# A change to a kernel

A Trainium2 kernel in raw Bass. Each change is traced through the code before it is run; then its result is given, and at the end why.

## The inputs

The reference program's inputs, by name, type and shape:

~~~text
L0_attn_x: float32 [4, 512, 256]
L0_attn_W_q: float32 [256, 256]
L0_attn_W_k: float32 [256, 256]
L0_attn_W_v: float32 [256, 256]
L0_attn_W_o: float32 [256, 256]
L0_ffn_Wr: float32 [256, 12]
L0_ffn_br: float32 [12]
L0_ffn_w1: float32 [12, 256, 640]
L0_ffn_b1: float32 [12, 640]
L0_ffn_w2: float32 [12, 640, 256]
L0_ffn_b2: float32 [12, 256]
L0_ffn_Wp1: float32 [256, 128]
L0_ffn_bp1: float32 [128]
L0_ffn_Wp2: float32 [128, 1]
L0_ffn_bp2: float32 [1]
L1_attn_kv_k: float32 [32, 128, 256]
L1_attn_kv_v: float32 [32, 128, 256]
L1_attn_Wq: float32 [256, 256]
L1_attn_Wo: float32 [256, 256]
L1_ffn_gate_w: float32 [8, 256]
L1_ffn_w_gate: float32 [8, 256, 176]
L1_ffn_w_up: float32 [8, 256, 176]
L1_ffn_w_down: float32 [8, 176, 256]
L1_ffn_shgate_w: float32 [256]
L1_ffn_shw_gate: float32 [256, 352]
L1_ffn_shw_up: float32 [256, 352]
L1_ffn_shw_down: float32 [352, 256]
~~~

## The kernel

This version passes the check below. Parts that the changes do not touch are left out, as marked.

~~~python
from contextlib import ExitStack
import concourse.bass as bass
from concourse import mybir
F32 = mybir.dt.float32
F32R = mybir.dt.float32r
BF16 = mybir.dt.bfloat16
U32 = mybir.dt.uint32
I32 = mybir.dt.int32
ACT = mybir.ActivationFunctionType
ALU = mybir.AluOpType
X = mybir.AxisListType.X
P = 128
D = 256
KD = D // P
NB = 4
S = 512
NT = NB * S // P
TB = S // P
EPS = 1e-5
E0, TOP0, I0 = 12, 3, 640
NI = I0 // P
HEADS, DH = 16, 16
KEYS = 4096
NKT = KEYS // P
HG = 4
NG = HEADS // HG
PARTS = 3
SIDE = 6
ROWS = SIDE * DH + PARTS
Q_PART = [0, 1, 2, 0, 1, 0]
K_PART = [0, 0, 0, 1, 1, 2]
VC = DH + 1
E1, TOP1, H1, HS1 = 8, 2, 176, 352
W1C = E1 * H1 + HS1
NSL = W1C // HS1
ND = -(-W1C // P)
DR = W1C - (ND - 1) * P
def build(nc, a, out):
    with ExitStack() as ctx:
        l2 = ctx.enter_context(ExitStack())
        def sb(name, shape, dt=F32, stack=ctx, side=None):
            return stack.enter_context(nc.sbuf_tensor(name, shape, dt, side=side))
        def sem(name):
            return ctx.enter_context(nc.semaphore(name))
        ps = ctx.enter_context(nc.psum_tensor("banks", [P, 8, 512], F32))
        kparts = nc.dram_tensor("key_parts", [PARTS, D, KEYS], BF16, kind="Internal").ap()
        qparts = nc.dram_tensor("query_parts", [PARTS, D, NB * S], BF16, kind="Internal").ap()
        x = sb("x", [P, NT, D])
        ident = sb("ident", [P, P])
        xn = sb("xn", [P, TB, D])
        xnT = sb("xnT", [P, KD, S])
# ... lines 52 to 59 left out
        step = sem("vector_step")
        def sems(names):
            return [sem(n) for n in names.split()]
        def clear(*used):
            with nc.Block() as block:
                @block.gpsimd
                def _(pool):
                    for s in used:
                        pool.sem_clear(s)
        class Chain:
            def __init__(self, dve):
                self.dve, self.n = dve, 0
            def __call__(self, ins):
                ins.then_inc(step, 1)
                self.n += 1
            def wait(self):
                self.dve.wait_ge(step, self.n)
        def f32(t):
            return t.bitcast(F32)
        class Lane:
            def __init__(self, tag, bank, xn, xnT, stack):
                self.bank, self.xn, self.xnT = bank, xn, xnT
                self.stats = sb("stats" + tag, [P, TB, 6], F32, stack)
                self.meanvar = sb("meanvar" + tag, [P, TB, 2], F32, stack)
                self.vareps = sb("vareps" + tag, [P, TB], F32, stack)
# ... lines 85 to 91 stand in the diff
            for t in range(TB):
# ... lines 93 to 104 stand in the diff
        def norm_scalar(act, n, L):
            act.wait_ge(L.turned, n + 1)
            for k in range(KD):
                nc.scalar.copy(L.xnT[:, k, :], ps[:, L.bank + k, :]).then_inc(L.taken, 1)
        def norm_tensor(pe, n, L):
            for t in range(TB):
                pe.wait_ge(L.norm_done, TB * n + t + 1)
                for k in range(KD):
                    last = nc.tensor.transpose(ps[:, L.bank + k, t * P:(t + 1) * P], L.xn[:, t, k * P:(k + 1) * P], ident[:])
            last.then_inc(L.turned, 1)
        main = Lane("", 0, xn, xnT, ctx)
        def choice_buffers(stack, nt):
            shapes = dict(z=[nt, E0], ez=[nt, E0], zmax=[nt], zsum=[nt], zrec=[nt], probs=[nt, E0], top=[nt, 8], topi=[nt, 8],
# ... lines 118 to 143 stand in the diff
            ch(nc.vector.tensor_copy(topf[:, 0:nt], topi[:, 0:nt]))
            ch.wait()
            for k in range(ntop):
                ch(nc.vector.tensor_tensor(hit[:, k, 0:nt, 0:ne], iota[:, 0:ne].unsqueeze(1).to_broadcast([P, nt, ne]),
                                           topf[:, 0:nt, k:k + 1].to_broadcast([P, nt, ne]), ALU.is_equal))
        with ExitStack() as l0:
# ... lines 150 to 171 left out
            def split_expert(eng, ops, i, done, before):
# ... lines 173 to 175 left out
                ops.tensor_tensor(w1l[i][:], w1f[:], f32(w1h[i][:]), ALU.subtract).then_inc(done, 1)
                ops.tensor_tensor(w2l[i][:], w2f[:], f32(w2h[i][:]), ALU.subtract).then_inc(done, 1)
            first_split = sem("first_split")
            with nc.Block() as block:
# ... lines 180 to 195 left out
                def _(pool):
                    nc.gpsimd.memset(ident[:], 0.0).then_inc(setup_done, 1)
                    pool.wait_ge(setup_done, 1)
                    nc.gpsimd.affine_select(out=ident[:], in_=ident[:], compare_op=ALU.not_equal, fill=1.0, base=0,
                                            pattern=[[-1, P]], channel_multiplier=1).then_inc(setup_done, 1)
# ... lines 201 to 209 left out
            with ExitStack() as at:
                scale = float(D) ** -0.5
# ... lines 212 to 229 left out
                with nc.Fori(0, NB // 2) as b2i:
                    def rows_of(c):
                        return lambda t: x[:, bass.ds(2 * TB * b2i + TB * c + t, 1), :].rearrange("p o d -> p (o d)")
                    with nc.Block() as block:
# ... lines 234 to 327 left out
                        def _(act):
                            for L in lanes:
                                norm_scalar(act, 0, L)
                            for L in lanes:
                                for m in range(KD):
                                    act.wait_ge(L.q_mm, m + 1)
                                    nc.scalar.activation(L.qT[:, m, :], ps[:, L.bank + 2 + m, :], ACT.Copy,
                                                         scale=scale).then_inc(L.q_taken, 1)
# ... lines 336 to 351 left out
                        def _(dve):
# ... lines 353 to 371 left out
                            for c, L in enumerate(lanes):
                                rows = rows_of(c)
                                dve.wait_ge(L.rrec_done, 1)
                                for i in range(TB):
                                    dve.wait_ge(L.proj_mm, i // 2 + 1)
                                    nc.vector.scalar_tensor_tensor(out=rows(i), in0=ps[:, L.bank + 2 + i // 2, (i % 2) * D:(i % 2 + 1) * D],
                                                                   scalar=L.rrec[:, i:i + 1], in1=rows(i),
                                                                   op0=ALU.mult, op1=ALU.add).then_inc(L.x_done, 1)
# ... lines 380 to 386 left out
                    clear(*[s for L in lanes for s in L.norm_sems + L.attn_sems])
            with ExitStack() as ex:
                hf = sb("hf", [P, 2, S], F32, ex)
                hh, hl = ([sb(f"h{n}{i}", [P, NI, S], F32R, ex) for i in range(2)] for n in "hl")
# ... lines 391 to 402 left out
                second_in, chosen_ready, z_ready, ez_ready, count_mm, cw_done, cw_turned, cw_taken, bias_mm = sems(
                    "second_in chosen_ready z_ready ez_ready count_mm cw_done cw_turned cw_taken bias_mm")
                with nc.Block() as block:
# ... lines 406 to 410 left out
                    def _(pe):
# ... lines 412 to 421 left out
                        for t in range(NT):
                            mm = nc.tensor.matmul(ps[:, t // 2, (t % 2) * D:(t % 2 + 1) * D], cwT[:, t * P:(t + 1) * P], b2[:],
                                                  start=True, stop=True)
                            if t % 2:
                                mm.then_inc(bias_mm, 1)
# ... lines 427 to 433 stand in the diff
                        ch(nc.vector.tensor_reduce(tsum[:], etop[:], X, ALU.add))
                        ch.wait()
                        ch(nc.vector.reciprocal(trec[:], tsum[:]))
                        ch.wait()
                        ch(nc.vector.tensor_tensor(wtop[:], etop[:], trec[:].unsqueeze(2).to_broadcast([P, NT, TOP0]), ALU.mult))
                        ch.wait()
                        for k in range(TOP0):
                            ch(nc.vector.tensor_tensor(whit[:, k], hit[:, k], wtop[:, :, k:k + 1].to_broadcast([P, NT, E0]), ALU.mult))
                        ch.wait()
                        for c0, src in ((0, whit), (E0, hit)):
                            ch(nc.vector.tensor_tensor(src[:, 0], src[:, 0], src[:, 1], ALU.add))
                            ch.wait()
                            nc.vector.tensor_tensor(chosen[:, :, c0:c0 + E0], src[:, 0], src[:, 2], ALU.add).then_inc(chosen_ready, 1)
                        dve.wait_ge(count_mm, 1)
                        ch(nc.vector.tensor_scalar(cnt[:], ps[:, 0, E0:2 * E0], 1.0, None, ALU.max))
                        ch.wait()
                        ch(nc.vector.reciprocal(crec[:], cnt[:]))
                        ch.wait()
                        ch(nc.vector.tensor_tensor(we[:], crec[:], ps[:, 0, 0:E0], ALU.mult))
                        ch.wait()
                        nc.vector.tensor_tensor(cw[:], chosen[:, :, E0:2 * E0], we[:].unsqueeze(1).to_broadcast([P, NT, E0]),
                                                ALU.mult).then_inc(cw_done, 1)
# ... lines 456 to 459 left out
                    def _(act):
                        act.wait_ge(z_ready, 1)
                        nc.scalar.activation(ez[:], z[:], ACT.Exp).then_inc(ez_ready, 1)
                        act.wait_ge(z_ready, 2)
                        nc.scalar.activation(etop[:], dtop[:], ACT.Exp).then_inc(ez_ready, 1)
                        for c in range(4):
                            act.wait_ge(cw_turned, c + 1)
                            nc.scalar.copy(cwT[:, c * S:(c + 1) * S], ps[0:E0, 1 + c, :]).then_inc(cw_taken, 1)
# ... lines 468 to 471 left out
                weights_in, weights_split, hidden_mm, out_mm, relu_done, parts_done, high_done, sum_done, keys_in, keys_out, key_parts = \
                    pair_sems = sems("weights_in weights_split hidden_mm out_mm relu_done parts_done high_done sum_done "
                                     "keys_in keys_out key_parts")
                STEPS = 2 * NB
                def three(out, ah, al, bh, bl, first, last):
                    nc.tensor.matmul(out, ah, bh, start=first, stop=False)
                    nc.tensor.matmul(out, ah, bl, start=False, stop=False)
                    return nc.tensor.matmul(out, al, bh, start=False, stop=last)
# ... lines 480 to 640 left out
        with ExitStack() as l1:
# ... lines 642 to 815 left out
            wdf = sb("wdf", [P, ND, D], F32, l2, "right")
# ... lines 817 to 835 left out
            def run_scores(g, last):
# ... lines 837 to 840 left out
                with nc.Block() as block:
# ... lines 842 to 933 left out
                    def _(act):
                        nc.scalar.copy(vcur[:, :, :, 0:DH], vnext[:].rearrange("p t (h d) -> p t h d", h=HG)).then_inc(values_moved, 1)
                        for n in range(NB * NKT * HG):
# ... lines 937 to 940 left out
                            nc.scalar.activation(pring[:, n % (2 * HG), :], ps[:, n % 3, :], ACT.Exp,
                                                 scale=float(DH) ** -0.5).then_inc(exp_done, 1)
                    @block.vector
                    def _(dve):
# ... lines 945 to 948 left out
                        def unit(kind, i, u):
                            nonlocal units
                            base = 3 + 2 * (units % 2)
                            dve.wait_ge(unit_mm, units + 1)
                            if kind == "max":
                                max_reduce(u, base).then_inc(unit_taken, 1)
# ... lines 955 to 957 left out
                            elif kind == "turn_max":
                                src = ps[0:HG * TB, base, 0:P]
                                if nth(i) > 1:
                                    dve.wait_ge(rows_in, 16 * PARTS * (nth(i) - 1))
                                for s in range(PARTS):
                                    part = nc.vector.tensor_copy(mrow[:, s, :], src)
                                    if s < PARTS - 1:
                                        ch(part)
                                        ch.wait()
# ... lines 967 to 970 left out
                                        else:
                                            ch(w)
                                            ch.wait()
                                        src = mres[:]
                                part.then_inc(rows_ready, 1)
                            else:
                                view = ps[:, base, :].rearrange("p (t h c) -> p t h c", t=TB, h=HG)
                                ch(nc.vector.reciprocal(orec[:], view[:, :, :, DH]))
                                ch.wait()
                                dst = acc[:, TB * i:TB * (i + 1), bass.ds(g * HG * DH, HG * DH)].rearrange(
# ... lines 981 to 999 left out
                        take_sums(NB - 1)
                        unit(*tail)
            with nc.Fori(0, NG - 1) as g:
                run_scores(g, False)
                clear(step, v_loaded, *q_loaded, *maxima_sems, *group_sems)
# ... lines 1005 to 1032 stand in the diff
                        if first:
# ... lines 1034 to 1040 stand in the diff
                    @block.gpsimd
                    def _(pool):
                        if front:
# ... lines 1044 to 1105 stand in the diff
                            elif n in (2, 3):
                                for t in range(2 * (n - 2), 2 * (n - 2) + 2):
                                    for k in range(KD):
                                        mm = nc.tensor.matmul(ps[:, 7, (t % 2) * D:(t % 2 + 1) * D], aT[:, k, t * P:(t + 1) * P],
                                                              wot[:, k, :], start=(k == 0), stop=(k == KD - 1))
                            elif n in (4, 5):
# ... lines 1112 to 1323 stand in the diff
    import concourse.bacc as _bacc
    from concourse import mybir as _mybir
    from concourse.bass_utils import run_bass_kernel_spmd as _run
    n = {k: _np.asarray(v) for k, v in inputs.items()}
    arrays = {k: n[k] for k in ("L0_attn_W_q", "L0_attn_W_k", "L0_attn_W_v", "L0_attn_W_o", "L0_ffn_Wr", "L0_ffn_br",
                                "L0_ffn_w1", "L0_ffn_w2", "L0_ffn_b2", "L0_ffn_Wp1", "L0_ffn_bp1", "L0_ffn_Wp2",
                                "L0_ffn_bp2")}
    arrays["x"] = n["L0_attn_x"].reshape(NB * S, D)
# ... lines 1332 to 1350 left out
~~~

## The check

Each version is built for the chip and then run in the instruction-level simulator with its race detector on. The run must end, and the outputs must be finite and agree with the reference within bounds. A version can fail by a data race, a semaphore race, a deadlock, NaN or inf, wrong values, a read of memory that it has not written, or a refusal by the build. The simulator fills memory that was never written with NaN and refuses most reads of bytes that still belong to an earlier tile. The race detector takes semaphore waits and drains, with what follows from them, as order. Queue order serves between TensorE's matmuls and transposes, except in the row-tile case below; on another engine it does not order a compute instruction's write after an earlier compute instruction's read, whatever the distance. It also counts as data races, when nothing orders them, two engines on one PSUM bank and 32-partition quadrant, reads included; two matmuls from different row tiles of one tiling mode into one bank and quadrant; and two Pool instructions in which different Q7 cores both read or both write the same 16 partitions, the cores being counted from each operand's start partition. A wait on an engine's compute instruction covers its earlier compute instructions. Most reads of SBUF or PSUM bytes last written under another tensor's name are refused, padding included.

## Change 1, to the kernel above

~~~diff
--- before.py
+++ after.py
@@ -85,7 +85,7 @@
                 self.rstd = sb("rstd" + tag, [P, TB], F32, stack)
                 self.stats_done, self.aggr_done, self.var_done, self.rstd_done, self.norm_done, self.turned, self.taken = self.norm_sems = (
                     [sem(n + tag) for n in ("ln_stats", "ln_aggr", "ln_var", "ln_rstd", "ln_norm", "ln_turned", "ln_taken")])
-        def norm_vector(dve, n, rows, L):
+        def norm_stats(dve, n, rows, L):
             for t in range(TB):
                 nc.vector.bn_stats(L.stats[:, t, :], rows(t)).then_inc(L.stats_done, 1)
             dve.wait_ge(L.stats_done, TB * (n + 1))
@@ -93,12 +93,16 @@
                 nc.vector.bn_aggr(L.meanvar[:, t, :], L.stats[:, t, :]).then_inc(L.aggr_done, 1)
             dve.wait_ge(L.aggr_done, TB * (n + 1))
             nc.vector.tensor_scalar(L.vareps[:], L.meanvar[:, :, 1], EPS, None, ALU.add).then_inc(L.var_done, 1)
+        def norm_apply(dve, n, rows, L):
             dve.wait_ge(L.rstd_done, n + 1)
             if n:
                 dve.wait_ge(L.turned, n)
             for t in range(TB):
                 nc.vector.tensor_scalar(L.xn[:, t, :], rows(t), L.meanvar[:, t, 0:1], L.rstd[:, t:t + 1],
                                         ALU.subtract, ALU.mult).then_inc(L.norm_done, 1)
+        def norm_vector(dve, n, rows, L):
+            norm_stats(dve, n, rows, L)
+            norm_apply(dve, n, rows, L)
         def norm_pool(pool, n, L):
             pool.wait_ge(L.var_done, n + 1)
             nc.gpsimd.tensor_tensor(L.rstd[:], L.vareps[:], mhalf[:], ALU.pow).then_inc(L.rstd_done, 1)
@@ -118,26 +122,26 @@
                           topf=[nt, 8], dtop=[nt, TOP0], etop=[nt, TOP0], tsum=[nt], trec=[nt], wtop=[nt, TOP0],
                           hit=[TOP0, nt, E0], whit=[TOP0, nt, E0])
             return [sb(f"{n}_{nt}", [P] + sh, U32 if n == "topi" else F32, stack) for n, sh in shapes.items()]
-        def choose(dve, ch, nt, ne, ntop, z_ready, ez_ready):
-            def tiles(t):
-                return t[:, 0:nt, 0:ne]
-            def spread(t):
-                return t[:, 0:nt].unsqueeze(2).to_broadcast([P, nt, ne])
+        def spread(t, nt, ne):
+            return t[:, 0:nt].unsqueeze(2).to_broadcast([P, nt, ne])
+        def choose_start(ch, nt, ne, z_ready):
             if ch.n:
                 ch.wait()
-            ch(nc.vector.tensor_reduce(zmax[:, 0:nt], tiles(z), X, ALU.max))
+            ch(nc.vector.tensor_reduce(zmax[:, 0:nt], z[:, 0:nt, 0:ne], X, ALU.max))
             ch.wait()
-            nc.vector.tensor_tensor(tiles(z), tiles(z), spread(zmax), ALU.subtract).then_inc(z_ready, 1)
+            nc.vector.tensor_tensor(z[:, 0:nt, 0:ne], z[:, 0:nt, 0:ne], spread(zmax, nt, ne), ALU.subtract).then_inc(z_ready, 1)
+        def choose_top(dve, ch, nt, ne, ez_ready):
             dve.wait_ge(ez_ready, 1)
-            ch(nc.vector.tensor_reduce(zsum[:, 0:nt], tiles(ez), X, ALU.add))
+            ch(nc.vector.tensor_reduce(zsum[:, 0:nt], ez[:, 0:nt, 0:ne], X, ALU.add))
             ch.wait()
             ch(nc.vector.reciprocal(zrec[:, 0:nt], zsum[:, 0:nt]))
             ch.wait()
-            ch(nc.vector.tensor_tensor(tiles(probs), tiles(ez), spread(zrec), ALU.mult))
+            ch(nc.vector.tensor_tensor(probs[:, 0:nt, 0:ne], ez[:, 0:nt, 0:ne], spread(zrec, nt, ne), ALU.mult))
             ch.wait()
             for i in range(nt):
                 ch(nc.vector.max(top[:, i, :], probs[:, i, 0:ne]))
             ch.wait()
+        def choose_hits(ch, nt, ne, ntop):
             for i in range(nt):
                 ch(nc.vector.max_index(topi[:, i, :], top[:, i, :], probs[:, i, 0:ne]))
             ch.wait()
@@ -427,7 +431,9 @@
                     @block.vector
                     def _(dve):
                         ch = Chain(dve)
-                        choose(dve, ch, NT, E0, TOP0, z_ready, ez_ready)
+                        choose_start(ch, NT, E0, z_ready)
+                        choose_top(dve, ch, NT, E0, ez_ready)
+                        choose_hits(ch, NT, E0, TOP0)
                         nc.vector.tensor_tensor(dtop[:], top[:, :, 0:TOP0], top[:, :, 0:1].to_broadcast([P, NT, TOP0]),
                                                 ALU.subtract).then_inc(z_ready, 1)
                         dve.wait_ge(ez_ready, 2)
@@ -1005,28 +1011,34 @@
             run_scores(NG - 1, True)
             clear(step)
         with ExitStack() as l3:
+            CR = PARTS * (E1 + 1)
             wgate = sb("wgate", [P, KD, E1 + 1], F32, l3)
             (z, ez, zmax, zsum, zrec, probs, top, topi, topf, dtop, etop, tsum, trec, wtop, hit, whit) = choice_buffers(l3, TB)
             wgh, wgl, wuh, wul = (sb(n, [P, KD, W1C], F32R, l3) for n in ("wgh", "wgl", "wuh", "wul"))
             wdh, wdl = (sb(n, [P, ND, D], F32R, l3) for n in ("wdh", "wdl"))
             xh2, xl2 = ([sb(f"x{n}2{i}", [P, KD, S], F32R, l3) for i in range(2)] for n in "hl")
-            comb = [sb(f"comb{i}", [P, TB, E1 + 1], F32, l3) for i in range(2)]
+            combT = [sb(f"combT{i}", [CR, S], BF16, l3) for i in range(2)]
+            owner = sb("owner", [CR, W1C], BF16, l3)
+            comb = sb("comb", [P, TB, E1 + 1], F32, l3)
+            cparts = sb("cparts", [P, TB, E1 + 1, PARTS], BF16, l3)
+            cpartsf = sb("cpartsf", [P, TB, CR], F32, l3)
             ab = sb("ab", [P, TB, D], F32, l3)
             aT = sb("aT", [P, KD, S], F32, l3)
             zs = sb("zs", [P, TB], F32, l3)
             ezs = sb("ezs", [P, TB], F32, l3)
-            NTB = -(-ND // 4)
-            gate_in, wd_split, stored = sems("gate_in wd_split stored")
-            (f_turned, f_taken, f_res, gate_mm, h_turned, down_mm, silu_done, gated_done, low_done, ab_done, x_moved, y_done,
-             high_taken, last_row_free, z_ready1, ez_ready1) = trip_sems = sems(
-                "front_turned front_taken front_x gate_mm h_turned down_mm silu_done gated_done low_done ab_done x_moved y_done "
-                "high_taken last_row_free z_ready1 ez_ready1")
+            gate_in, wd_split, owner_set = sems("gate_in wd_split owner_set")
+            (front_mm, front_taken, front_x, ab_done, z_ready1, ez_ready1, moved, gate_mm, bcast_mm, silu_done, m1_done, m2_done,
+             high_done, low_done, down_mm, y_done, stored) = trip_sems = sems(
+                "front_mm front_taken front_x ab_done z_ready1 ez_ready1 moved gate_mm bcast_mm silu_done m1_done m2_done "
+                "high_taken low_taken down_mm y_done stored")
+            RING = 3
+            PE_FRONT = {0: 0, 1: 1, 2: 2, 3: 3, 6: 4, 7: 5, 8: 6, 12: 7}
             def trip(b, ffn, front, first):
                 nb = b + 1
                 rows_n = lambda t: x[:, bass.ds(TB * nb + t, 1), :].rearrange("p o d -> p (o d)")
-                rows_b = lambda t: x[:, bass.ds(TB * b + t, 1), :].rearrange("p o d -> p (o d)")
                 if first:
                     rows_n = lambda t: x[:, t, :]
+                height = lambda c: P if c < ND - 1 else DR
                 with nc.Block() as block:
                     @block.sync
                     def _(sp):
@@ -1034,7 +1046,7 @@
                             sp.dma_start(wgate[:], a["gateT"].rearrange("(k p) e -> p k e", p=P)).then_inc(gate_in, 16)
                             sp.wait_ge(gate_in, 16)
                         if ffn:
-                            sp.wait_ge(y_done, TB)
+                            sp.wait_ge(y_done, 2)
                             sp.dma_start(out.rearrange("(t p) d -> p t d", p=P)[:, bass.ds(TB * b, TB), :], yout[:]
                                          ).then_inc(stored, 16)
                             sp.wait_ge(stored, 16)
@@ -1044,62 +1056,55 @@
                             src = acc[:, 0:TB, :] if first else acc[:, bass.ds(TB * nb, TB), :]
                             nc.gpsimd.tensor_copy(ab[:], src).then_inc(ab_done, 1)
                             norm_pool(pool, 0, main)
-                            if first:
-                                nc.gpsimd.tensor_copy(wdh[:, 0:ND - 1], wdf[:, 0:ND - 1]).then_inc(wd_split, 1)
-                                pool.wait_ge(wd_split, 1)
-                                nc.gpsimd.tensor_copy(wdh[0:DR, ND - 1], wdf[0:DR, ND - 1]).then_inc(wd_split, 1)
-                                pool.wait_ge(wd_split, 2)
-                                nc.gpsimd.tensor_tensor(wdl[:, 0:ND - 1], wdf[:, 0:ND - 1], f32(wdh[:, 0:ND - 1]),
-                                                        ALU.subtract).then_inc(wd_split, 1)
-                                pool.wait_ge(wd_split, 3)
-                                nc.gpsimd.tensor_tensor(wdl[0:DR, ND - 1], wdf[0:DR, ND - 1], f32(wdh[0:DR, ND - 1]),
-                                                        ALU.subtract)
+                        if first:
+                            routed = owner[:, 0:E1 * H1].rearrange("r (e h) -> r e h", e=E1)
+                            nc.gpsimd.memset(owner[:], 1.0).then_inc(owner_set, 1)
+                            pool.wait_ge(owner_set, 1)
+                            nc.gpsimd.affine_select(out=routed, in_=routed, compare_op=ALU.is_ge, fill=0.0, base=0,
+                                                    pattern=[[-PARTS, E1], [0, H1]], channel_multiplier=1).then_inc(owner_set, 1)
+                            nc.gpsimd.affine_select(out=owner[:, E1 * H1:W1C], in_=owner[:, E1 * H1:W1C], compare_op=ALU.is_ge,
+                                                    fill=0.0, base=-PARTS * E1, pattern=[[0, HS1]],
+                                                    channel_multiplier=1).then_inc(owner_set, 1)
+                            pool.wait_ge(owner_set, 3)
+                            nc.gpsimd.affine_select(out=routed, in_=routed, compare_op=ALU.is_ge, fill=0.0, base=PARTS - 1,
+                                                    pattern=[[PARTS, E1], [0, H1]], channel_multiplier=-1).then_inc(owner_set, 1)
+                            pool.wait_ge(wd_split, 2)
+                            nc.gpsimd.tensor_tensor(wdl[:, 0:ND - 1], wdf[:, 0:ND - 1], f32(wdh[:, 0:ND - 1]), ALU.subtract)
+                            nc.gpsimd.tensor_tensor(wdl[0:DR, ND - 1], wdf[0:DR, ND - 1], f32(wdh[0:DR, ND - 1]), ALU.subtract)
                     @block.tensor
                     def _(pe):
                         def three(out_, ah, al, bh, bl, begin, end):
                             nc.tensor.matmul(out_, ah, bh, start=begin, stop=False)
                             nc.tensor.matmul(out_, ah, bl, start=False, stop=False)
                             return nc.tensor.matmul(out_, al, bh, start=False, stop=end)
-                        def gate_up(i):
-                            if i == 0:
-                                pe.wait_ge(x_moved, 2)
-                            for s in range(NSL):
-                                n = NSL * i + s
-                                if n >= 2:
-                                    pe.wait_ge(gated_done, n - 1)
-                                for wh, wl, bank in ((wgh, wgl, 0), (wuh, wul, 1)):
-                                    for k in range(KD):
-                                        tok, col = slice(i * P, (i + 1) * P), slice(s * HS1, (s + 1) * HS1)
-                                        mm = three(ps[:, 2 * (n % 2) + bank, 0:HS1], xh2[0][:, k, tok], xl2[0][:, k, tok],
-                                                   wh[:, k, col], wl[:, k, col], k == 0, k == KD - 1)
+                        def gate_up(c):
+                            r = height(c)
+                            if c >= 2:
+                                pe.wait_ge(m1_done, c - 1)
+                            for wh, wl, bank in ((wgh, wgl, 0), (wuh, wul, 2)):
+                                for k in range(KD):
+                                    col = slice(c * P, c * P + r)
+                                    mm = three(ps[0:r, bank + c % 2, :], wh[:, k, col], wl[:, k, col], xh2[0][:, k, :],
+                                               xl2[0][:, k, :], k == 0, k == KD - 1)
                                 mm.then_inc(gate_mm, 1)
-                        def turn(i):
-                            pe.wait_ge(gated_done, NSL * (i + 1))
-                            for q in range(NTB):
-                                n = NTB * i + q
-                                if n >= 2:
-                                    pe.wait_ge(low_done, n - 1)
-                                for c in range(4 * q, min(ND, 4 * q + 4)):
-                                    r = P if c < ND - 1 else DR
-                                    mm = nc.tensor.transpose(ps[0:r, 4 + n % 2, (c % 4) * P:(c % 4 + 1) * P],
-                                                             h[:, i % 2, c * P:c * P + r], ident[:])
-                                mm.then_inc(h_turned, 1)
-                        def down(i):
-                            pe.wait_ge(low_done, NTB * (i + 1))
-                            if i:
-                                pe.wait_ge(y_done, i)
-                            for c in range(ND):
-                                r = P if c < ND - 1 else DR
-                                mm = three(ps[:, 6, 0:D], hTh[0:r, i % 2, c, :], hTl[0:r, i % 2, c, :], wdh[0:r, c, :],
-                                           wdl[0:r, c, :], c == 0, c == ND - 1)
+                        def weights(c):
+                            if c:
+                                pe.wait_ge(m2_done, c)
+                            nc.tensor.matmul(ps[0:height(c), 4, :], owner[:, c * P:c * P + height(c)], combT[0][:],
+                                             start=True, stop=True).then_inc(bcast_mm, 1)
+                        def down(c):
+                            r = height(c)
+                            pe.wait_ge(low_done, c + 1)
+                            for t in range(TB):
+                                tok = slice(t * P, (t + 1) * P)
+                                mm = three(ps[:, 5 + t // 2, (t % 2) * D:(t % 2 + 1) * D], hh[0:r, c % RING, tok], hl[0:r, c % RING, tok],
+                                           wdh[0:r, c, :], wdl[0:r, c, :], c == 0 and t % 2 == 0, c == ND - 1)
                             mm.then_inc(down_mm, 1)
                         def front_step(n):
-                            if not front:
-                                return
                             if n == 0:
                                 pe.wait_ge(ab_done, 1)
                             else:
-                                pe.wait_ge(f_taken, n)
+                                pe.wait_ge(front_taken, n)
                             if n in (0, 1):
                                 for t in range(TB):
                                     mm = nc.tensor.transpose(ps[:, 7, t * P:(t + 1) * P], ab[:, t, n * P:(n + 1) * P], ident[:])
@@ -1112,212 +1117,199 @@
                                 pe.wait_ge(main.norm_done, TB)
                                 for t in range(TB):
                                     mm = nc.tensor.transpose(ps[:, 7, t * P:(t + 1) * P], xn[:, t, (n - 4) * P:(n - 3) * P], ident[:])
-                            else:
+                            elif n == 6:
                                 if first:
                                     pe.wait_ge(gate_in, 16)
                                 for t in range(TB):
                                     for k in range(KD):
                                         mm = nc.tensor.matmul(ps[:, 7, t * 16:t * 16 + E1 + 1], xnT[:, k, t * P:(t + 1) * P],
                                                               wgate[:, k, :], start=(k == 0), stop=(k == KD - 1))
-                            mm.then_inc(f_turned, 1)
+                            else:
+                                for t in range(TB):
+                                    mm = nc.tensor.transpose(ps[0:CR, 7, t * P:(t + 1) * P], cpartsf[:, t, :], ident[:])
+                            mm.then_inc(front_mm, 1)
                         if not ffn:
-                            for n in range(7):
+                            for n in range(8):
                                 front_step(n)
                             return
-                        gate_up(0)
-                        front_step(0)
-                        gate_up(1)
-                        front_step(1)
-                        turn(0)
-                        down(0)
-                        front_step(2)
-                        gate_up(2)
-                        front_step(3)
-                        turn(1)
-                        down(1)
-                        gate_up(3)
-                        front_step(4)
-                        turn(2)
-                        front_step(5)
-                        down(2)
-                        front_step(6)
-                        turn(3)
-                        down(3)
+                        pe.wait_ge(moved, 3)
+                        for c in range(ND):
+                            gate_up(c)
+                            weights(c)
+                            if front and c in PE_FRONT:
+                                front_step(PE_FRONT[c])
+                            if c >= 2:
+                                down(c - 2)
+                        down(ND - 2)
+                        down(ND - 1)
                     @block.scalar
                     def _(act):
-                        def silu(i):
-                            for s in range(NSL):
-                                n = NSL * i + s
-                                act.wait_ge(gate_mm, n + 1)
-                                if n >= 2:
-                                    act.wait_ge(gated_done, n - 1)
-                                nc.scalar.activation(sg[:, n % 2, :], ps[:, 2 * (n % 2), 0:HS1], ACT.Silu).then_inc(silu_done, 1)
-                        def take(i):
-                            for q in range(NTB):
-                                n = NTB * i + q
-                                act.wait_ge(h_turned, n + 1)
-                                if i >= 2 and q == 0:
-                                    act.wait_ge(down_mm, i - 1)
-                                full = min(ND - 1, 4 * q + 4) - 4 * q
-                                cp = nc.scalar.copy(hTh[:, i % 2, 4 * q:4 * q + full, :], ps[:, 4 + n % 2, 0:full * P])
-                                if 4 * q + 4 >= ND:
-                                    cp.then_inc(last_row_free, 1)
-                                    cp = nc.scalar.copy(hTh[0:DR, i % 2, ND - 1, :], ps[0:DR, 4 + n % 2, full * P:(full + 1) * P])
-                                cp.then_inc(high_taken, 1)
-                        def front_take(n):
-                            if not front:
-                                return
-                            act.wait_ge(f_turned, n + 1)
-                            dst = (aT, aT, None, None, xnT, xnT)[n]
-                            nc.scalar.copy(dst[:, n % 2, :], ps[:, 7, :]).then_inc(f_taken, 1)
-                        if not ffn:
-                            front_take(0)
-                            front_take(1)
-                            front_take(4)
-                            front_take(5)
+                        def silu(c):
+                            act.wait_ge(gate_mm, 2 * c + 1)
+                            if c >= 2:
+                                act.wait_ge(m1_done, c - 1)
+                            r = height(c)
+                            nc.scalar.activation(sg[0:r, c % 2, :], ps[0:r, c % 2, :], ACT.Silu).then_inc(silu_done, 1)
+                        def high(c):
+                            act.wait_ge(m2_done, c + 1)
+                            if c >= RING:
+                                act.wait_ge(down_mm, c - RING + 1)
+                            r = height(c)
+                            nc.scalar.copy(hh[0:r, c % RING, :], hf[0:r, c % 2, :]).then_inc(high_done, 1)
+                        def take(n):
+                            act.wait_ge(front_mm, n + 1)
+                            dst = {0: aT, 1: aT, 4: xnT, 5: xnT}.get(n)
+                            if n == 7:
+                                nc.scalar.copy(combT[1][:], ps[0:CR, 7, :]).then_inc(front_taken, 1)
+                            else:
+                                nc.scalar.copy(dst[:, n % 2, :], ps[:, 7, :]).then_inc(front_taken, 1)
+                        def exps():
                             act.wait_ge(z_ready1, 1)
                             nc.scalar.activation(ez[:, 0:TB, 0:E1], z[:, 0:TB, 0:E1], ACT.Exp).then_inc(ez_ready1, 1)
                             nc.scalar.activation(ezs[:], zs[:], ACT.Exp, scale=-1.0).then_inc(ez_ready1, 1)
+                        if not ffn:
+                            take(0)
+                            take(1)
+                            nc.scalar.copy(wdh[:, 0:ND - 1], wdf[:, 0:ND - 1]).then_inc(wd_split, 1)
+                            nc.scalar.copy(wdh[0:DR, ND - 1], wdf[0:DR, ND - 1]).then_inc(wd_split, 1)
+                            nc.scalar.copy(wgh[:], wgf[:]).then_inc(wd_split, 1)
+                            nc.scalar.copy(wuh[:], wuf[:]).then_inc(wd_split, 1)
+                            take(4)
+                            take(5)
+                            exps()
+                            take(7)
                             return
-                        silu(0)
-                        front_take(0)
-                        silu(1)
-                        front_take(1)
-                        take(0)
-                        silu(2)
-                        take(1)
-                        silu(3)
-                        front_take(4)
-                        take(2)
-                        front_take(5)
-                        if front:
-                            act.wait_ge(z_ready1, 1)
-                            nc.scalar.activation(ez[:, 0:TB, 0:E1], z[:, 0:TB, 0:E1], ACT.Exp).then_inc(ez_ready1, 1)
-                            nc.scalar.activation(ezs[:], zs[:], ACT.Exp, scale=-1.0).then_inc(ez_ready1, 1)
-                        take(3)
+                        nc.scalar.copy(xl2[0][:], f32(xl2[1][:])).then_inc(moved, 1)
+                        for c in range(ND):
+                            silu(c)
+                            if c:
+                                high(c - 1)
+                            n = PE_FRONT.get(c)
+                            if front and n in (0, 1, 4, 5, 7):
+                                take(n)
+                            if front and n == 6:
+                                exps()
+                        high(ND - 1)
                     @block.vector
                     def _(dve):
                         ch = Chain(dve)
-                        def gated(i):
-                            if i >= 2:
-                                dve.wait_ge(h_turned, NTB * (i - 1))
-                            for s in range(NSL):
-                                n = NSL * i + s
-                                dve.wait_ge(silu_done, n + 1)
-                                parts = 2 if s < NSL - 1 else 1
-                                w = HS1 // parts
-                                for e in range(parts):
-                                    ins = nc.vector.scalar_tensor_tensor(
-                                        out=h[:, i % 2, s * HS1 + e * w:s * HS1 + (e + 1) * w],
-                                        in0=sg[:, n % 2, e * w:(e + 1) * w], scalar=comb[0][:, i, 2 * s + e:2 * s + e + 1],
-                                        in1=ps[:, 2 * (n % 2) + 1, e * w:(e + 1) * w], op0=ALU.mult, op1=ALU.mult)
-                                ins.then_inc(gated_done, 1)
-                        def low(i):
-                            for q in range(NTB):
-                                n = NTB * i + q
-                                dve.wait_ge(high_taken, n + 1)
-                                if i >= 2 and q == 0:
-                                    dve.wait_ge(down_mm, i - 1)
-                                full = min(ND - 1, 4 * q + 4) - 4 * q
-                                if 4 * q + 4 >= ND:
-                                    dve.wait_ge(last_row_free, i + 1)
-                                    nc.vector.tensor_tensor(hTl[0:DR, i % 2, ND - 1, :], ps[0:DR, 4 + n % 2, full * P:(full + 1) * P],
-                                                            f32(hTh[0:DR, i % 2, ND - 1, :]), ALU.subtract)
-                                nc.vector.tensor_tensor(hTl[:, i % 2, 4 * q:4 * q + full, :].rearrange("p c t -> p (c t)"),
-                                                        ps[:, 4 + n % 2, 0:full * P],
-                                                        f32(hTh[:, i % 2, 4 * q:4 * q + full, :]).rearrange("p c t -> p (c t)"),
-                                                        ALU.subtract).then_inc(low_done, 1)
-                        def result(i):
-                            dve.wait_ge(down_mm, i + 1)
-                            nc.vector.tensor_tensor(yout[:, i, :], rows_b(i), ps[:, 6, 0:D], ALU.add).then_inc(y_done, 1)
+                        def gated(c):
+                            r = height(c)
+                            dve.wait_ge(silu_done, c + 1)
+                            dve.wait_ge(gate_mm, 2 * c + 2)
+                            nc.vector.tensor_tensor(hm[0:r, :], sg[0:r, c % 2, :], ps[0:r, 2 + c % 2, :], ALU.mult).then_inc(m1_done, 1)
+                            dve.wait_ge(m1_done, c + 1)
+                            dve.wait_ge(bcast_mm, c + 1)
+                            nc.vector.tensor_tensor(hf[0:r, c % 2, :], hm[0:r, :], ps[0:r, 4, :], ALU.mult).then_inc(m2_done, 1)
+                        def low(c):
+                            r = height(c)
+                            dve.wait_ge(high_done, c + 1)
+                            nc.vector.tensor_tensor(hl[0:r, c % RING, :], hf[0:r, c % 2, :], f32(hh[0:r, c % RING, :]),
+                                                    ALU.subtract).then_inc(low_done, 1)
                         def add_projection(n):
-                            if not front:
-                                return
-                            dve.wait_ge(f_turned, n + 1)
+                            dve.wait_ge(front_mm, n + 1)
                             for t in range(2 * (n - 2), 2 * (n - 2) + 2):
                                 w = nc.vector.tensor_tensor(rows_n(t), rows_n(t), ps[:, 7, (t % 2) * D:(t % 2 + 1) * D], ALU.add)
                                 if t % 2 == 0:
-                                    w.then_inc(f_res, 1)
-                            w.then_inc(f_taken, 1)
-                        def norm_next():
-                            if not front:
-                                return
-                            dve.wait_ge(f_res, 2)
-                            dve.wait_ge(f_taken, 4)
-                            norm_vector(dve, 0, rows_n, main)
+                                    w.then_inc(front_x, 1)
+                            w.then_inc(front_taken, 1)
+                        def next_stats():
+                            dve.wait_ge(front_x, 2)
+                            dve.wait_ge(front_taken, 4)
+                            norm_stats(dve, 0, rows_n, main)
                         def next_parts():
-                            if not front:
-                                return
-                            dve.wait_ge(f_taken, 6)
+                            dve.wait_ge(front_taken, 6)
                             ch(nc.vector.tensor_copy(xh2[1][:], xnT[:]))
                             ch.wait()
                             ch(nc.vector.tensor_tensor(xl2[1][:], xnT[:], f32(xh2[1][:]), ALU.subtract))
-                        def route():
-                            if not front:
-                                return
-                            dve.wait_ge(f_turned, 7)
+                        def route_start():
+                            dve.wait_ge(front_mm, 7)
                             lg = ps[:, 7, 0:TB * 16].rearrange("p (i e) -> p i e", e=16)
                             ch(nc.vector.tensor_copy(zs[:], lg[:, :, E1]))
-                            ch(nc.vector.tensor_copy(z[:, 0:TB, 0:E1], lg[:, :, 0:E1]))
-                            choose(dve, ch, TB, E1, TOP1, z_ready1, ez_ready1)
-                            ch(nc.vector.tensor_tensor(tsum[:, 0:TB], top[:, 0:TB, 0], top[:, 0:TB, 1], ALU.add))
+                            nc.vector.tensor_copy(z[:, 0:TB, 0:E1], lg[:, :, 0:E1]).then_inc(front_taken, 1)
+                            dve.wait_ge(front_taken, 7)
+                            choose_start(ch, TB, E1, z_ready1)
+                        def combine():
+                            ch(nc.vector.tensor_tensor(tsum[:], top[:, :, 0], top[:, :, 1], ALU.add))
                             ch.wait()
-                            ch(nc.vector.reciprocal(trec[:, 0:TB], tsum[:, 0:TB]))
+                            ch(nc.vector.reciprocal(trec[:], tsum[:]))
                             ch.wait()
-                            ch(nc.vector.tensor_tensor(wtop[:, 0:TB, 0:TOP1], top[:, 0:TB, 0:TOP1],
-                                                       trec[:, 0:TB].unsqueeze(2).to_broadcast([P, TB, TOP1]), ALU.mult))
+                            ch(nc.vector.tensor_tensor(wtop[:, :, 0:TOP1], top[:, :, 0:TOP1], spread(trec, TB, TOP1), ALU.mult))
                             ch.wait()
                             for k in range(TOP1):
-                                ch(nc.vector.tensor_tensor(whit[:, k, 0:TB, 0:E1], hit[:, k, 0:TB, 0:E1],
-                                                           wtop[:, 0:TB, k:k + 1].to_broadcast([P, TB, E1]), ALU.mult))
+                                ch(nc.vector.tensor_tensor(whit[:, k, :, 0:E1], hit[:, k, :, 0:E1],
+                                                           wtop[:, :, k:k + 1].to_broadcast([P, TB, E1]), ALU.mult))
                             ch.wait()
-                            ch(nc.vector.tensor_tensor(comb[1][:, :, 0:E1], whit[:, 0, 0:TB, 0:E1], whit[:, 1, 0:TB, 0:E1], ALU.add))
+                            ch(nc.vector.tensor_tensor(comb[:, :, 0:E1], whit[:, 0, :, 0:E1], whit[:, 1, :, 0:E1], ALU.add))
                             dve.wait_ge(ez_ready1, 2)
                             ch(nc.vector.tensor_scalar(ezs[:], ezs[:], 1.0, None, ALU.add))
                             ch.wait()
-                            ch(nc.vector.reciprocal(comb[1][:, :, E1], ezs[:]))
+                            ch(nc.vector.reciprocal(comb[:, :, E1], ezs[:]))
+                        def combine_parts():
+                            for s in range(PARTS):
+                                ch.wait()
+                                ch(nc.vector.tensor_copy(cparts[:, :, :, s], comb[:]))
+                                ch.wait()
+                                if s < PARTS - 1:
+                                    ch(nc.vector.tensor_tensor(comb[:], comb[:], cparts[:, :, :, s], ALU.subtract))
+                            nc.vector.tensor_copy(cpartsf[:], cparts[:].rearrange("p t e s -> p t (e s)")).then_inc(front_taken, 1)
                         if not ffn:
                             add_projection(2)
                             add_projection(3)
-                            norm_next()
-                            for hi, lo, src in ((wgh, wgl, wgf), (wuh, wul, wuf)):
-                                ch(nc.vector.tensor_copy(hi[:], src[:]))
-                                ch.wait()
-                                ch(nc.vector.tensor_tensor(lo[:], src[:], f32(hi[:]), ALU.subtract))
+                            next_stats()
+                            norm_apply(dve, 0, rows_n, main)
                             next_parts()
-                            route()
+                            route_start()
+                            choose_top(dve, ch, TB, E1, ez_ready1)
+                            choose_hits(ch, TB, E1, TOP1)
+                            combine()
+                            combine_parts()
+                            for n, (hi, lo, src) in enumerate(((wgh, wgl, wgf), (wuh, wul, wuf))):
+                                dve.wait_ge(wd_split, 3 + n)
+                                nc.vector.tensor_tensor(lo[:], src[:], f32(hi[:]), ALU.subtract)
                             return
-                        nc.vector.tensor_copy(xh2[0][:], f32(xh2[1][:])).then_inc(x_moved, 1)
-                        nc.vector.tensor_copy(xl2[0][:], f32(xl2[1][:])).then_inc(x_moved, 1)
-                        ch(nc.vector.tensor_copy(comb[0][:], comb[1][:]))
-                        ch.wait()
-                        gated(0)
-                        gated(1)
-                        low(0)
-                        add_projection(2)
-                        result(0)
-                        gated(2)
-                        add_projection(3)
-                        low(1)
-                        norm_next()
-                        result(1)
-                        gated(3)
-                        low(2)
-                        next_parts()
-                        result(2)
-                        route()
-                        low(3)
-                        result(3)
+                        nc.vector.tensor_copy(xh2[0][:], f32(xh2[1][:])).then_inc(moved, 1)
+                        nc.vector.tensor_copy(combT[0][:], combT[1][:]).then_inc(moved, 1)
+                        for c in range(ND):
+                            gated(c)
+                            if c:
+                                low(c - 1)
+                            if front:
+                                if c == 2:
+                                    add_projection(2)
+                                elif c == 3:
+                                    add_projection(3)
+                                    next_stats()
+                                elif c == 4:
+                                    norm_apply(dve, 0, rows_n, main)
+                                elif c == 7:
+                                    next_parts()
+                                elif c == 8:
+                                    route_start()
+                                elif c == 9:
+                                    choose_top(dve, ch, TB, E1, ez_ready1)
+                                elif c == 10:
+                                    choose_hits(ch, TB, E1, TOP1)
+                                    combine()
+                                elif c == 11:
+                                    combine_parts()
+                        low(ND - 1)
+                        for q in range(2):
+                            dve.wait_ge(down_mm, ND)
+                            nc.vector.tensor_tensor(yout[:, 2 * q:2 * q + 2, :].rearrange("p t d -> p (t d)"),
+                                                    x[:, bass.ds(TB * b + 2 * q, 2), :].rearrange("p t d -> p (t d)"),
+                                                    ps[:, 5 + q, :], ALU.add).then_inc(y_done, 1)
             trip(-1, False, True, True)
-            clear(step, stored, *trip_sems, *main.norm_sems)
+            clear(step, *trip_sems, *main.norm_sems)
             l2.close()
-            sg = sb("sg", [P, 2, HS1], F32, l3)
-            h = sb("h", [P, 2, W1C], F32, l3)
-            hTh, hTl = (sb(n, [P, 2, ND, P], F32R, l3) for n in ("hTh", "hTl"))
+            sg = sb("sg", [P, 2, S], F32, l3)
+            hm = sb("hm", [P, S], F32, l3)
+            hf = sb("hf1", [P, 2, S], F32, l3)
+            hh, hl = (sb(n, [P, RING, S], F32R, l3) for n in ("hh", "hl"))
             yout = sb("yout", [P, TB, D], F32, l3)
             with nc.Fori(0, NB - 1) as b:
                 trip(b, True, True, False)
-                clear(step, stored, *trip_sems, *main.norm_sems)
+                clear(step, *trip_sems, *main.norm_sems)
             trip(NB - 1, True, False, False)
 def kernel(**inputs):
     import numpy as _np
~~~

### Trace

1. Hunks in order.
- `norm_vector` is split into `norm_stats` and `norm_apply`. Same buffers and semaphores.
- `choose` becomes `choose_start`, `choose_top` and `choose_hits`, with `spread` as a helper. The caller in the expert stage calls all three in order.
- New buffers in `l3`: `combT`, `owner`, a single `comb`, `cparts`, `cpartsf`. The `trip_sems` set is new, with `RING = 3` and `PE_FRONT`.
- Sync waits for `y_done` 2.
- Pool builds `owner` and makes `wdl`. ACT now makes `wdh`, `wgh` and `wuh`.
- PE: `gate_up` on banks 0-3, `weights` on bank 4, `down` on banks 5-6, front on bank 7 with an added step 7.
- ACT and DVE loops run over `ND` column chunks. `sg`, `hm`, `hf`, `hh`, `hl` replace `h`, `hTh`, `hTl`.

2. Constants. W1C = 8·176 + 352 = 1760, ND = 14, DR = 96, CR = 3·9 = 27. The last chunk is columns 1664 to 1759, which fits.

3. The splits. `norm_apply` waits `rstd_done` before it reads `meanvar`; `rstd` follows `var_done`, whose instruction comes after the `aggr_done` wait. `choose_hits` starts after the `ch.wait()` that ends `choose_top`. In the expert stage the three calls give the old sequence back. These hunks change nothing there.

4. Space. The early additions are `combT` 2048, `owner` 3520, `cparts` 216 and `cpartsf` 432 bytes, with `comb` shrinking by 144. After `l2.close()` the new buffers take 4096+2048+4096+12288 = 22528 bytes against 45568 before. The total at the early peak cannot be formed, since lines 52-59 and others are left out.

5. Pool in trip(-1). `memset(owner)` gives `owner_set` 1, which is waited for. Two selects on disjoint columns give 3, waited for before the second select of `routed`. Row r survives for expert e when 3e ≤ r ≤ 3e+2, and r ≥ 24 for the shared columns. All start at partition 0, so each core keeps its own 16 partitions. `wait_ge(wd_split, 2)` covers both `wdh` copies on ACT. DVE waits 3 and 4 for `wgh` and `wuh`. This part agrees.

6. Front handshake in trip(-1). Increments of `front_taken` in their forced order:
- `take(0)` → 1, `take(1)` → 2 (ACT).
- `add_projection(2)` → 3, `add_projection(3)` → 4 (DVE, one per call, on the last `w`).
- `take(4)` → 5, `take(5)` → 6 (ACT).
- `route_start`: the copy of `z` → 7. Its own `dve.wait_ge(front_taken, 7)` agrees.
- `combine_parts`: the copy into `cpartsf` → 8.
- `take(7)` → 9.

Steps 1 to 6 on PE wait `pe.wait_ge(front_taken, n)`, and each count is the one that step needs. Step 6 waits 6, so `xnT` is complete.

7. Does step 7 wait for `cpartsf`? Its lines are `pe.wait_ge(front_taken, n)` with n = 7, then `nc.tensor.transpose(ps[0:CR, 7, ...], cpartsf[:, t, :], ident[:])`. The count 7 comes from the `z` copy. That is enough to free bank 7, since the `zs` copy is earlier on DVE. It is one short of the increment that marks `cpartsf` written. No other wait sits between: `if not ffn: for n in range(8): front_step(n)` has nothing else on PE, and the `else` branch has no wait.

8. How far apart are the two? When 7 is reached, DVE still has to run `choose_start`, wait for ACT's `exps`, then `choose_top`, `choose_hits`, `combine` and three rounds of `combine_parts`. PE needs only its semaphore wait and goes at once. Nothing on PE waits for any of that chain, so the read comes first on any plausible timing in trip(-1).

9. What do the bytes hold? `cpartsf` is allocated in `l3`, and its only writer is the last line of `combine_parts`. In trip(-1), the first trip, no byte was written under that name. Space in `l3` follows the closing of earlier stacks such as `l1`, so the bytes are either unwritten (NaN) or last written under another tensor's name. Either way the four transposes read something nobody has stored as `cpartsf`. If a run went on, the DVE write would also race with that read.

10. The same step in an ffn trip. `front_step(7)` runs at c = 12, after `weights(12)` waits `m2_done` 12, that is m2 of chunk 11. On DVE `combine_parts` comes after `gated(11)` and `low(10)`, so that wait does not cover it. The gap is there too, with stale data.

11. The ring of the feed-forward. `hh` slot c%3 is rewritten after `down_mm` c−2, which ends `down(c-3)`; `hl` follows by `high_done`. `hf` slot c%2: before m2(c) DVE waits `m1_done` c+1 on an instruction issued after `low(c-2)`, which covers that read; `high(c-2)` is covered by the `high_done` wait in `low(c-2)`. Those close.

12. `hm` has one slot. m1(c) writes it while m2(c−1) reads it. Before m1(1) DVE waits `silu_done` 2 and `gate_mm` 4. `silu(1)` comes before `high(0)` on ACT, and `gate_up(1)` comes after `weights(0)`, which waits for no m2. So no wait implies `m2_done` 1. For c = 7, `silu(7)` follows `high(5)` (`m2_done` 6) and `gate_up(7)` follows `weights(6)` (also 6), while 7 is needed. On VectorE queue order does not order that write after the read. This is a second fault, a data race, but only from trip 0 on.

13. PSUM accumulation in `down`. Banks 5 and 6 each take two column halves. `start` is set only for c = 0 with t even. The Trainium skill's PSUM page says that such a start clears the `has_written` bits of the whole bank on those quadrants, so the odd t then overwrites its half and later chunks add. This is sound. `weights` reuses bank 4 after `m2_done` c, and `gate_up` reuses its banks after `m1_done` c−1, which covers the earlier silu read through `silu_done`. No deadlock appears: `down(c-2)` needs `low_done` c−1, which depends only on chunks already issued.

14. Weighing. The missing order on `cpartsf` is met first, in trip(-1), and there the read precedes the only write, so the refused read of bytes not written under that name should come before any race report. The `hm` race is later. A data race report for the same access is the nearest alternative, NaN the next. The forecast is a failure by a read of memory not yet written as `cpartsf`.

Verdict before the run: it reads memory that it has not written, or goes out of bounds (chance of passing: 3 in 100).

### Result

The version failed with a data race.

~~~text
RaceCondition: Single-core race (core 0)
WRITE(cpartsf) without proper synchronization with prior op READ(cpartsf) which is PE instruction #11028, but this WRITE is only synchronized with PE instructions through #11027.
Prior Instruction I-13132 :  PE Matmult wait:S[front_taken]>=7 out=[dt.float32@banks_set+3584:[[4096, 27], [1, 128]]] in=[dt.float32@ident_set:[[128, 128], [1, 128]], dt.float32@cpartsf_set:[[108, 128], [1, 27]]] start_tensor_calc=True stop_tensor_calc=True is_transpose=True tile_size=(128, 32) tile_position=(0, 0) 
Current Instruction I-13239 : DVE TensorCopy wait:S[vector_step]>=31 out=[dt.float32@cpartsf_set:[[108, 128], [1, 108]]] in=[dt.bfloat16@cparts_set:[[108, 128], [1, 108]]]  update:S[front_taken]++1
~~~

## Trying a fix

Steps 7 to 9 found this: the read is the Matmult I-13132, held only by front_taken>=7; the write is the DVE TensorCopy I-13239, which increments front_taken. Its order reaches PE #11027, not #11028. Step 7 must wait for 8. Step 12's race on hm is mended too.

~~~diff
--- before.py
+++ after.py
@@ -1105,5 +1105,5 @@
                                 pe.wait_ge(ab_done, 1)
                             else:
-                                pe.wait_ge(front_taken, n)
+                                pe.wait_ge(front_taken, 8 if n == 7 else n)
                             if n in (0, 1):
                                 for t in range(TB):
@@ -1198,4 +1198,6 @@
                             dve.wait_ge(silu_done, c + 1)
                             dve.wait_ge(gate_mm, 2 * c + 2)
+                            if c:
+                                dve.wait_ge(m2_done, c)
                             nc.vector.tensor_tensor(hm[0:r, :], sg[0:r, c % 2, :], ps[0:r, 2 + c % 2, :], ALU.mult).then_inc(m1_done, 1)
                             dve.wait_ge(m1_done, c + 1)
~~~

Count 8 comes from the cpartsf copy, so the transposes follow it; take(7) adds 9 only after them. In a feed-forward trip PE waits at c = 12 for work DVE does at c = 11, so no cycle forms. The wait on m2_done c names an instruction already issued on DVE and orders the rewrite of hm. No space is added. What remains is a fault in later trips or left-out lines. Chance of passing: 88 in 100.

The patched version stopped with an error in the simulator.

~~~text
RuntimeError: I-13773: start=False matmul into banks outside an open accumulation group in that PSUM bank (none started, already stopped, or the data belongs to another group): missing start=True?
~~~

### A second try, on top of the first

The cpartsf race is gone: the run passed trip(-1), and another fault that the first one hid now shows. The message refuses I-13773, a start=False matmul with no open group in its bank; it names neither trip nor chunk. In down, t = 0 and 1 share bank 5, t = 2 and 3 share bank 6, and only c = 0 with even t starts a group. The new argument c == ND - 1 stops it at both parities. At c = 13, t = 0 closes bank 5, and the first matmul of t = 1 then comes with start=False; bank 6 repeats this at t = 2 and 3. A likely count of instructions from I-13239 also points to that place. Step 13 weighed only the start. The group must stop once per bank, on its last matmul: odd t of the last chunk.

~~~diff
--- before.py
+++ after.py
@@ -1099,5 +1099,5 @@
                                 tok = slice(t * P, (t + 1) * P)
                                 mm = three(ps[:, 5 + t // 2, (t % 2) * D:(t % 2 + 1) * D], hh[0:r, c % RING, tok], hl[0:r, c % RING, tok],
-                                           wdh[0:r, c, :], wdl[0:r, c, :], c == 0 and t % 2 == 0, c == ND - 1)
+                                           wdh[0:r, c, :], wdl[0:r, c, :], c == 0 and t % 2 == 0, c == ND - 1 and t % 2 == 1)
                             mm.then_inc(down_mm, 1)
                         def front_step(n):
~~~

Each of banks 5 and 6 now has one start, at c = 0 with even t, and one stop, at c = 13 with odd t. Every start=False matmul between them lies in the open group, and DVE reads only after down_mm 14, past both stops. No wait, count or byte changes. The risk is that the check objects to the odd half's first write at c = 0, or that a later fault was hidden. Chance of passing: 84 in 100.

The patched version passed the check.

The run confirms that the three edits of the two tries pass together; the patched version was not run on a chip. It cures the `cpartsf` fault. The wait on `m2_done` is needed by the code under the check's rules but was not tested alone. The count from I-13239 was only a likely one, as the second try says.

## Why change 1 failed

Two rules decide. By the check, only semaphore waits, drains and what follows from them order VectorE and TensorE, so step 7 needs a count that cannot be reached before the `cpartsf` copy is complete. Before the change the front chain ended at step 6, and DVE both wrote and read `comb`.

The second is the simulator's, as its message puts it for this kernel's matmuls: a matmul without a start must fall inside a group still open in its bank. A group interleaved over two column halves of one bank is therefore stopped once, by the last matmul in the bank. Before the change each token block had bank 6 to itself in `down(i)`, with one start at the first chunk and one stop at the last.

A chip would be harmed by the first: the Trainium skill's architecture page says engines synchronize only through semaphores, so nothing keeps the routing weights from being transposed before they exist. The second would not change its sums, so the second try's edit only satisfies the simulator's rule on groups: the PSUM page says that `last_mm` has no observable effect and leaves the bits set.

The trace in hindsight. Steps 7 and 8 found the pair, the missing count and the order read before write. Step 14 went wrong: "the refused read of bytes not written under that name should come before any race report". Step 9 had rested that on what the bytes hold, and step 14 ranked a refusal above the race, though the check says only that most such reads are refused. The printed code already gave a certain race, and step 9 itself says the write "would also race with that read". Why the read was not refused first, the message does not say.

Step 13 weighed the start flags of `down` and called them sound, but left the stop flags out. They ended each bank's group at the even half of the last chunk, and the second run stopped on that kind of fault.

Recounted, steps 4, 10 and 11 hold, and so do the first seven increments of step 6. Step 6 calls the whole order forced, which is false for its last two: in the failing version `take(7)` waits only for `front_mm` 8, and nothing orders it after the `combine_parts` copy, so either may be the eighth. With step 7 waiting for 8 in the patched version, `take(7)` is the ninth. Step 12's `hm` race is supported by the code, but no run reported it: the first try mended it together with the first fault.

To carry over. When one counter chains steps across engines, check for each added step that its waits, on this counter or on another, order it after the producer of the operand as well as after whoever frees the PSUM bank. If an unordered pair is found, keep the race beside a refusal in the forecast: the check refuses most reads of bytes last written under another tensor's name, not all. When several outputs share one bank, check where the group stops as well as where it starts.
